# Transformer block: quantised product and feed-forward, cross-attention, mixture of experts

A Trainium2 kernel in raw Bass, and a series of changes to it. Each change is traced through the code, then its result is given.

Five instruction queues cooperate through named semaphores: the sync engine issues DMA loads and transposing DMAs, and the other four compute. The large buffers are views carved out of one `arena` tensor at fixed KiB offsets, so several names share bytes at different times, and eight PSUM banks are reused by index. Most matrix operands are split into a high and a low float16 half, and `product` sums three of their matmuls. The 33 feed-forward weight chunks pass through short rings (`raws`, `deq`, `wt`), with scaling, rounding and splitting shared among GpSimd, scalar and vector engines. Feed-forward activations are quantised with range parameters that `parameters` leaves in `aqp`, and the vector engine orders its own dependent steps through the counter `own`.

## The inputs

The reference program's inputs, by name, type and shape:

~~~text
x: float32 [2, 256, 512]
ctx_4096: float32 [2, 512, 512]
mask_1x1xSxS2_ff0: float32 [1, 1, 256, 512]
L0_xattn_x1_scale: float32 [1]
L0_xattn_x1_zp: float32 [1]
L0_xattn_x2_scale: float32 [1]
L0_xattn_x2_zp: float32 [1]
L0_ffn_w_gate: float32 [1376, 512]
L0_ffn_w_up: float32 [1376, 512]
L0_ffn_w_down: float32 [512, 1376]
L1_xattn_q_proj_w: float32 [4096, 512]
L1_xattn_k_proj_w: float32 [1024, 512]
L1_xattn_v_proj_w: float32 [1024, 512]
L1_xattn_o_proj_w: float32 [512, 4096]
L1_xattn_q_norm_w: float32 [128]
L1_xattn_k_norm_w: float32 [128]
L1_ffn_router_w: float32 [512, 16]
L1_ffn_router_b: float32 [16]
L1_ffn_router_bias: float32 [16]
L1_ffn_ew1: float32 [16, 512, 128]
L1_ffn_eb1: float32 [16, 128]
L1_ffn_ew2: float32 [16, 512, 128]
L1_ffn_eb2: float32 [16, 128]
L1_ffn_ew3: float32 [16, 128, 512]
L1_ffn_eb3: float32 [16, 512]
L1_ffn_sw1: float32 [512, 256]
L1_ffn_sb1: float32 [256]
L1_ffn_sw2: float32 [512, 256]
L1_ffn_sb2: float32 [256]
L1_ffn_sw3: float32 [256, 512]
L1_ffn_sb3: float32 [512]
~~~

## The kernel

This version passes the check below. Parts that the changes do not touch are left out, as marked.

~~~python
import concourse.bass as bass
from concourse import mybir
from contextlib import ExitStack
F32 = mybir.dt.float32
F16 = mybir.dt.float16
BF16 = mybir.dt.bfloat16
I32 = mybir.dt.int32
U16 = mybir.dt.uint16
ALU = mybir.AluOpType
ACT = mybir.ActivationFunctionType
AX = mybir.AxisListType
P = 128
B, SQ, D = 2, 256, 512
SKV = 512
TOK, KV = B * SQ, B * SKV
NT = TOK // P
KD = D // P
MT = KV // P
F = 1376
FT = (F + P - 1) // P
QB = 32
NCH = 3 * FT
H, HK, DH = 32, 8, 128
R = H // HK
NE, NS, INTER = 16, 2, 128
EX = NE + NS
EPS = 1e-5
MAGIC = 12582912.0
QMAX = 65535.0
TINY = 1e-12
SX = 16.0
SW = 64.0
SXW = SX * SW
SINT = 2.0 ** -8
SP = 1024.0
RAW = 7
DQ = 3
SB = 4
LATE = 5
KB = 4
KW = 4
WS = FT
ER = 3
SC = 8
class Chain:
    def __init__(self, eng, sem):
        self.eng, self.sem, self.n, self.k = eng, sem, 0, 0
    def mark(self, ins):
        ins.then_inc(self.sem, 1)
        self.n, self.k = self.n + 1, self.k + 1
        return self.n
    def link(self, ins):
        self.eng.wait_ge(self.sem, self.mark(ins))
    def wait(self, value):
        self.eng.wait_ge(self.sem, value)
    def loop(self, lo, hi, per, body):
        base, k = self.n, self.k
        with self.eng.Fori(lo, hi) as i:
# ... lines 59 to 62 left out
def expert_at(e):
    if not isinstance(e, int):
        return e + 1
    return 0 if e == 0 else 1 if e == EX - 1 else e + 1
def low_owner(n):
    return 0 if n >= FT + 2 and n % 2 == 0 else 1
def low_count(n):
    return sum(low_owner(m) == low_owner(n) for m in range(n + 1))
def plain_loop(eng, lo, hi, body):
    with eng.Fori(lo, hi) as i:
        body(i)
def wait_apart(eng, sem, value, there):
    if not isinstance(value, int):
        eng.compute_val(value)
        eng.wait_ge(*there)
    eng.wait_ge(sem, value)
def block_kernel(nc, x, ctx, ctx_t, quant_par, ident_in, ffn_w, kv_w, mask, norm_w, wq, wo,
                 router_w, router_b, moe_w, moe_b, moe_b3, tri_in, out):
    es = ExitStack()
    with es:
        arena = es.enter_context(nc.sbuf_tensor("arena", [P, 204 * 256], F32))
        def carve(kib, shape, dtype=F32):
            n = 1
            for s in shape:
                n *= s
            words = n if dtype in (F32, I32) else n // 2
            start = int(kib * 256)
            v = arena[:, start:start + words]
            if dtype != F32:
                v = v.bitcast(dtype)
            if len(shape) == 2:
                v = v.rearrange("p (a b) -> p a b", a=shape[0])
            if len(shape) == 3:
                v = v.rearrange("p (a b c) -> p a b c", a=shape[0], b=shape[1])
            return v
        xres = carve(0, (NT, D))
        xn = carve(8, (NT, D))
        xt = [carve(16, (KD, TOK), F16), carve(20, (KD, TOK), F16)]
        ct = [carve(24, (KD, KV), F16), carve(32, (KD, KV), F16)]
        kt = carve(40, (2 * HK, KV), F16)
        vv = [carve(72, (MT, HK * DH), F16), carve(88, (MT, HK * DH), F16)]
        ctx_t_raw = carve(88, (KD, KV))
        ctx_raw = carve(150, (MT, D))
        q2 = carve(166, (MT, D), BF16)
        q1 = carve(174, (NT, D), BF16)
        q1t = carve(178, (KD, TOK), BF16)
        wfx = carve(104, (WS, 2 * D), F16)
        wf = [wfx[:, :, 0:D], wfx[:, :, D:2 * D]]
        deq = carve(60, (DQ, D))
        wt = carve(66, (DQ, 2 * D), F16)
        kw_raw = carve(126, (KD, D))
        kw = [carve(134, (2, KD * D), F16), carve(142, (2, KD * D), F16)]
        up = carve(150, (FT, TOK))
        gate = carve(172, (FT, TOK))
        upq, gateq = carve(150, (FT, TOK), I32), carve(172, (FT, TOK), I32)
        s16 = carve(8, (SB, TOK), U16)
        og = [carve(150, (FT, TOK), F16), carve(161, (FT, TOK), F16)]
        raws = [carve(194 + 2 * i if i < 5 else 46 + 2 * i, (D,)) for i in range(RAW)]
        sq0 = carve(16, (2, D))
# ... lines 122 to 147 left out
        lg, score, masked = carve(156.5, (NT, NE)), carve(156.75, (NT, NE)), carve(157, (NT, NE))
        gmax, keep, kbig = carve(157.25, (NT, 4)), carve(157.5, (NT, 4)), carve(157.75, (NT, 4))
        lmax, lsum, linv = carve(158, (NT,)), carve(158.125, (NT,)), carve(158.25, (NT,))
        rank = carve(158.5, (NT, NE))
        second = carve(159.75, (NT, NE))
        order, top = carve(155.5 + 0.5, (NE,)), carve(156.25, (NT,))
        gts, gsc = carve(158.75, (NT, EX)), carve(159.25, (NT, EX))
        tri = carve(123, (NE, NE))
        rbb = carve(122.5, (2, NE))
        rt_a = carve(160, (NT, NE * NE))
        rt_b = carve(164, (NT, NE * NE))
        def small(name, shape, dtype=F32):
            return es.enter_context(nc.sbuf_tensor(name, [P] + list(shape), dtype))
        ident = small("ident", [P])
        identb = small("identb", [P], BF16)
        onesf = small("onesf", [P])
        ones = small("ones", [P], BF16)
        nh = small("nh", [16])
        par = small("par", [4])
        pc = small("pc", [8])
        st6 = small("st6", [NT, 6])
        mv = small("mv", [NT, 2])
        ve = small("ve", [NT])
        rs = small("rs", [NT])
        rq = small("rq", [NT])
        rsum = small("rsum", [NT])
        mm2 = small("mm2", [2, FT])
        ext = small("ext", [2])
        row2 = small("row2", [4])
        aqp = small("aqp", [5, 8])
        dsc = small("dsc", [SC, 16])
        dsi = small("dsi", [SC, 16])
        ss = small("ss", [2, R])
        rk = small("rk", [2, R])
        nw = small("nw", [2])
        nws = small("nws", [2])
        mneg = small("mneg", [R])
        den = small("den", [R])
        rden = small("rden", [R])
        mb = small("mb", [2, EX])
        mbs = small("mbs", [2, EX])
        warm = small("warm", [1])
        def one(v, i):
            return v[:, bass.ds(i, 1)].squeeze(1) if not isinstance(i, int) else v[:, i]
        def cols(v, a, n):
            return v[:, bass.ds(a, n)]
        ps = es.enter_context(nc.psum_tensor("ps", [P, 8, 512], F32))
        def bank(i):
            return one(ps, i)
        def hidden_bank(n, k):
            return bank(k + (KB if n == 0 else 0))
        def key_bank(u):
            return bank((0, 4, 5, 6)[u % KB])
        def quarters(v):
            return v.rearrange("p (a b) -> p a b", a=4)
        names = set()
        def sem(name):
            assert name not in names
            names.add(name)
            return es.enter_context(nc.semaphore(name))
# ... lines 208 to 250 left out
        def _(sp):
# ... lines 252 to 256 left out
            def sp_wait(s, value):
                wait_apart(sp, s, value, (in_x, 16))
# ... lines 259 to 264 left out
            def kw_load(c):
                if c >= 1:
                    sp.wait_ge(kw_lo, KD * c)
                sp.dma_start(kw_raw, kv_w[(c + 2) % KW]).then_inc(in_kw, 16)
# ... lines 269 to 280 left out
            def turn_k(u):
                c, m = u // MT, u % MT
                sp.wait_ge(k_lo, u + 1)
                sp.dma_start_transpose(kt[:, 2 * R * c:2 * R * (c + 1), m * P:(m + 1) * P],
                                       ks[:, u % 2].rearrange("p a b -> p (a b)")).then_inc(k_tr[u % 2], 16)
# ... lines 286 to 295 left out
            for i in range(DQ):
                sp.wait_ge(w_tr[i], 16 * ((NCH - 1 - i) // DQ + 1))
            for u in range(MT, 2 * MT - 2):
                turn_k(u)
# ... lines 300 to 311 left out
            def load_q(g):
                sp_wait(aw_lo, g * 8 - 4)
                src = wq[g] if isinstance(g, int) else wq[bass.ds(g, 1)].squeeze(0)
                sp.dma_start(aq_raw[:, 0], src).then_inc(in_aq, 16)
            def load_o(g):
                sp_wait(aw_lo, g * 8)
                src = wo[g] if isinstance(g, int) else wo[bass.ds(g, 1)].squeeze(0)
                sp.dma_start(ao_raw[:, 0], src).then_inc(in_ao, 16)
# ... lines 320 to 327 left out
            def load_experts(e):
                if e >= 1:
                    sp.wait_ge(in_me, 16 * e)
                sp.dma_start(me_raw[:, e], moe_w[expert_at(e)]).then_inc(in_me, 16)
            def four_turns(j, more=True, first=False):
                turn_p(j, 1)
                if first:
# ... lines 335 to 372 left out
        def _(g):
# ... lines 374 to 376 left out
            g.wait_ge(const_g, 1)
            def rstd(k, lo=0, hi=NT):
                g.wait_ge(var_ready, k + 1)
                g.tensor_tensor(rs[:, lo:hi], ve[:, lo:hi], nh[:, lo:hi], ALU.pow).then_inc(rstd_ready, 1)
            rstd(0)
            def ct_low(k):
                g.wait_ge(ct_hi, k + 1)
                g.tensor_tensor(ct[1][:, k], ctx_t_raw[:, k], ct[0][:, k], ALU.subtract).then_inc(ct_lo, 1)
            def kw_scale(c, k):
                if k == 0:
                    g.wait_ge(in_kw, 16 * (c + 1))
                g.tensor_scalar(kw_raw[:, k], kw_raw[:, k], SW, 1.0, ALU.mult, ALU.mult).then_inc(kw_sc, 1)
            def kw_low(c, k):
                g.wait_ge(kw_hi, KD * c + k + 1)
                g.tensor_tensor(kw[1][:, c % 2, k * D:(k + 1) * D], kw_raw[:, k], kw[0][:, c % 2, k * D:(k + 1) * D],
                                ALU.subtract).then_inc(kw_lo, 1)
            def kw_split(c):
                for k in range(KD):
                    kw_scale(c, k)
                for k in range(KD):
                    kw_low(c, k)
            def divide(n):
                g.wait_ge(w_inv, n // 2 + 1)
                v = raws[n % RAW].rearrange("p (a b) -> p a b", b=QB)
                s = one(dsi, n % SC).unsqueeze(2).broadcast_to([P, D // QB, QB])
                g.tensor_tensor(v, v, s, ALU.mult).then_inc(w_div, 1)
            def scale_back(n):
                g.wait_ge(w_rnd, n + 1)
                v = raws[n % RAW].rearrange("p (a b) -> p a b", b=QB)
                s = one(dsc, n % SC).unsqueeze(2).broadcast_to([P, D // QB, QB])
                if n >= DQ:
                    g.wait_ge(w_lo[low_owner(n - DQ)], low_count(n - DQ))
                g.tensor_tensor(deq[:, n % DQ].rearrange("p (a b) -> p a b", b=QB), v, s, ALU.mult).then_inc(w_deq, 1)
            def low(n):
                g.wait_ge(w_hi, n + 1)
                g.tensor_tensor(wt[:, n % DQ, D:2 * D], deq[:, n % DQ], wt[:, n % DQ, 0:D], ALU.subtract)\
                    .then_inc(w_lo[0], 1)
            def weights(n):
                if n + 2 < NCH and low_owner(n + 2) == 0:
                    low(n + 2)
                if n + 3 < NCH:
                    scale_back(n + 3)
                if n + 5 < NCH:
                    divide(n + 5)
            def v_low(u):
                g.wait_ge(v_cp, u + 1)
                c, m = u // MT, u % MT
                g.tensor_tensor(cols(vv[1][:, m], c * D, D), vf[c][:, u % 2], cols(vv[0][:, m], c * D, D),
                                ALU.subtract).then_inc(v_lo, 1)
            def k_pow(u):
                g.wait_ge(k_ms, u + 1)
                if u >= 2:
                    g.wait_ge(k_nm, u - 1)
                g.tensor_tensor(rk[:, u % 2], ss[:, u % 2], nh[:, 0:R], ALU.pow).then_inc(k_rs, 1)
            def k_low(u):
                g.wait_ge(k_hi, u + 1)
                g.tensor_tensor(ks[:, u % 2, :, DH:2 * DH], quarters(kn0[:, 0]), ks[:, u % 2, :, 0:DH],
                                ALU.subtract).then_inc(k_lo, 1)
            ct_low(0)
            for k in range(KD):
# ... lines 437 to 443 left out
            divide(1)
            v_low(0)
            for k in range(KD):
                kw_scale(1, k)
            divide(2)
            v_low(1)
            kw_low(1, 0)
            kw_low(1, 1)
            v_low(2)
            scale_back(0)
            kw_low(1, 2)
            kw_low(1, 3)
            v_low(3)
            scale_back(1)
            v_low(4)
            divide(3)
            v_low(5)
            v_low(6)
            scale_back(2)
            for u in range(MT - 1, MT + 1):
                v_low(u)
            divide(4)
            weights(0)
            for k in range(KD):
                kw_scale(2, k)
                if k < KD - 1:
                    weights(1 + k)
            for j in range(1, 5):
                weights(2 * j + 2)
                kw_low(2, j - 1)
                if j < 4:
                    weights(2 * j + 3)
                v_low(MT + j)
            for j in range(3):
                weights(2 * j + 11)
                if j == 2:
                    kw_scale(3, 0)
                    kw_scale(3, 1)
                weights(2 * j + 12)
                if j == 2:
                    kw_scale(3, 2)
                    kw_scale(3, 3)
                v_low(MT + 5 + j)
            for k in range(KD):
                weights(17 + k)
                kw_low(3, k)
            assert 17 + KD == 2 * FT - 1
            weights(2 * FT - 1)
            weights(2 * FT)
            for i in range(1, FT - 1):
                weights(2 * FT + i)
                u = i // 2 - 1
                if i % 2 and u >= 0:
                    k_pow(u)
                    if u >= 1:
                        k_low(u - 1)
            for u in range(4, 2 * MT):
# ... lines 501 to 503 left out
            def attention_split(g_, part, half, between=None):
# ... lines 505 to 514 left out
                for k, src, lo, hi in pieces:
                    g.wait_ge(aw_hi, g_ * 8 + part * 4 + k + 1)
                    g.tensor_tensor(lo, src, hi, ALU.subtract).then_inc(aw_lo, 1)
            def hidden_rstd(t):
                g.wait_ge(h_var, t + 1)
                g.tensor_tensor(rs[:, t:t + 1], ve[:, t:t + 1], nh[:, t:t + 1], ALU.pow).then_inc(h_rs, 1)
# ... lines 521 to 526 left out
            def q_pow(u):
                g.wait_ge(a_ms, u + 1)
                g.tensor_tensor(rk[:, 0], ss[:, 0], nh[:, 0:R], ALU.pow).then_inc(a_rs, 1)
            def attention_step(j, s, split=True):
                u = 4 * j + s
                if split:
# ... lines 533 to 548 left out
            def low_in(e, q):
                g.wait_ge(m_hi_in, e + 1)
                g.tensor_tensor(me[1][:, q, 0:2 * D], one(me_raw, e % ER)[:, 0:2 * D], me[0][:, q, 0:2 * D],
                                ALU.subtract).then_inc(m_lo_in, 1)
            def low_out(e, q):
                g.wait_ge(m_hi_out, e + 1)
                g.tensor_tensor(me[1][:, q, 2 * D:3 * D], one(me_raw, e % ER)[:, 2 * D:3 * D],
                                me[0][:, q, 2 * D:3 * D], ALU.subtract).then_inc(m_lo_out, 1)
            for s in range(1, 4):
                attention_step(HK - 1, s, False)
# ... lines 559 to 563 left out
            def expert_turn(j):
                for s in range(2):
                    low_in(2 * j + s, s)
                    low_out(2 * j + s - 1, 1 - s)
# ... lines 568 to 570 left out
        def _(a):
            def copy(out_, in_, scale=1.0, bias=0.0):
                return a.activation(out_, in_, ACT.Copy, scale=scale, bias=bias)
# ... lines 574 to 597 left out
            def hidden_high(n, scale):
                for k in range(KD):
                    a.wait_ge(xt_ps, KD * n + k + 1)
                    copy(xt[0][:, k], hidden_bank(n, k), scale).then_inc(xt_hi, 1)
            def round_weights(n):
                w = raws[n % RAW]
                a.wait_ge(w_div, n + 1)
                copy(w, w, SW, MAGIC).then_inc(w_mag, 1)
                a.wait_ge(w_mag, n + 1)
                copy(w, w, 1.0, -MAGIC).then_inc(w_rnd, 1)
            def v_out(u):
                c, m = u // MT, u % MT
# ... lines 610 to 615 left out
            def k_square(u):
                a.wait_ge(k_ps, u + 1)
                if u >= 2:
                    a.wait_ge(k_ms, u - 1)
                a.activation(sq0[:, u % 2], key_bank(u), ACT.Square).then_inc(k_sq, 1)
# ... lines 621 to 634 left out
            def weight_high(n):
                a.wait_ge(w_deq, n + 1)
                if n >= DQ:
                    a.wait_ge(w_tr[n % DQ], 16 * (n // DQ))
                copy(wt[:, n % DQ, 0:D], deq[:, n % DQ]).then_inc(w_hi, 1)
# ... lines 640 to 656 left out
            v_out(MT)
            def tile_out(n, dst):
                a.wait_ge(f_ps, n + 1)
                copy(dst[:, n % FT], bank(n % 2), aqp[:, 0, 4:5]).then_inc(f_cp, 1)
            def tile_turn(n, dst):
                weight_high(n + 2)
                if n + 4 < NCH:
                    round_weights(n + 4)
                tile_out(n, dst)
# ... lines 666 to 677 left out
            def gate_sigmoid(i):
                a.wait_ge(g_dq, i + 1)
                a.activation(sig[:, i % 2], gateq[:, i], ACT.Sigmoid, scale=aqp[:, 2, 3:4]).then_inc(own_a, 1)
                a.wait_ge(own_a, i + 1)
                copy(s16[:, i % SB], sig[:, i % 2], 65536.0).then_inc(s_y, 1)
            weight_high(2 * FT + 2)
            round_weights(2 * FT + 4)
            a.activation(warm[:, :], nh[:, 0:1], ACT.Sigmoid)
            a.wait_ge(par_ready, 3)
            a.wait_ge(v_lo, 2 * MT)
            for i in range(FT):
# ... lines 689 to 706 left out
            def attention_high(g_, part, k):
                n = g_ * 8 + part * 4 + k
                a.wait_ge(aw_sc, n + 1)
                copy(cols(one((aq, ao)[part][0], g_ % 2), k * D, D),
                     (aq_raw, ao_raw)[part][:, 0, k * D:(k + 1) * D]).then_inc(aw_hi, 1)
            def out_high(i):
                a.wait_ge(o_int, i + 1)
                copy(one(og[0], i), one(gateq, i), SINT).then_inc(o_hi, 1)
            out_high(0)
            out_high(1)
# ... lines 717 to 722 left out
            def tile_high(t):
                a.wait_ge(h_ps, t + 1)
                copy(xt[0][:, :, t * P:(t + 1) * P], quarters(bank(6 + t % 2)), SX).then_inc(h_hi, 1)
            def q_square(u):
                a.wait_ge(a_q, u + 1)
                a.activation(sqa[:, 0], bank(4), ACT.Square).then_inc(a_sq, 1)
            def q_high(u):
                a.wait_ge(a_qt, u + 1)
                copy(qt[0], quarters(bank(5)), nws[:, 0:1]).then_inc(a_qh, 1)
            def o_high(u):
                a.wait_ge(a_o, u + 1)
                copy(ot[0], quarters(bank(6)), 1.0 / SP).then_inc(a_oh, 1)
            def p_high(u, h):
                a.wait_ge(a_p, 4 * u + h + 1)
                if not isinstance(u, int) or u >= 1:
                    a.wait_ge(a_tr[h], 16 * u)
                copy(ph[:, h, 0], sc[:, h]).then_inc(a_ph, 1)
            def attention_step(j, s, split=True):
                u = 4 * j + s
                more = not isinstance(j, int) or u + 1 < HK * NT
# ... lines 743 to 774 left out
            def scale(e):
                wait_apart(a, in_me, (e + 1) * 16, (in_ctt, 16))
                copy(one(me_raw, e % ER), one(me_raw, e % ER), SW).then_inc(m_sc, 1)
            def high_in(e, q):
                if not isinstance(e, int) or e >= 2:
                    wait_apart(a, m_h, (e - 1) * 2, (in_ctt, 16))
                wait_apart(a, m_sc, e + 1, (in_ctt, 16))
                copy(me[0][:, q, 0:2 * D], one(me_raw, e % ER)[:, 0:2 * D]).then_inc(m_hi_in, 1)
            def high_out(e, q):
                if not isinstance(e, int) or e >= 2:
                    wait_apart(a, m_y, (e - 1) * NT, (in_ctt, 16))
                wait_apart(a, m_sc, e + 1, (in_ctt, 16))
                copy(me[0][:, q, 2 * D:3 * D], one(me_raw, e % ER)[:, 2 * D:3 * D]).then_inc(m_hi_out, 1)
# ... lines 788 to 809 left out
            def gates_out():
                a.wait_ge(g_t, 1)
                copy(gt[0:NE + 1, 0], bank(1)[0:NE + 1, :]).then_inc(g_c, 1)
# ... lines 813 to 838 left out
        def _(pe):
            def product(out_, lhs, rhs, first, last):
                pe.matmul(out_, lhs[0], rhs[0], start=first, stop=False)
                pe.matmul(out_, lhs[0], rhs[1], start=False, stop=False)
                return pe.matmul(out_, lhs[1], rhs[0], start=False, stop=last)
            pe.wait_ge(const_v, 2)
            pe.wait_ge(q1_ready, 1)
            for k in range(KD):
# ... lines 847 to 856 left out
            pe.wait_ge(q1t_ready, KD)
            for t in range(NT):
                for k in range(KD):
                    mm = pe.matmul(bank(2)[:, t:t + 1], q1t[:, k, t * P:(t + 1) * P], ones[:, 0:1],
                                   start=k == 0, stop=k == KD - 1)
            mm.then_inc(row_ps, 1)
            for t in range(NT):
                for k in range(KD):
                    mm = pe.matmul(bank((4, 5, 0, 1)[t]), q1t[:, k, t * P:(t + 1) * P], q2[:, t // 2 * KD + k],
                                   start=k == 0, stop=k == KD - 1)
                mm.then_inc(x1_ps, 1)
            def spread(k):
                pe.wait_ge(ext_ready, k + 1)
                pe.transpose(bank(7)[0:2, 0:P], ext[:, :], ident[:, :]).then_inc(ext_t, 1)
                pe.wait_ge(row_ready, k + 1)
                pe.matmul(bank(7)[:, P:P + 2], onesf[0:2, :], row2[0:2, 2:4], start=True, stop=True).then_inc(ext_b, 1)
            def hidden_transposes(n):
                pe.wait_ge(xn_ready, n + 1)
                for k in range(KD):
                    for t in range(NT):
                        mm = pe.transpose(hidden_bank(n, k)[:, t * P:(t + 1) * P], xn[:, t, k * P:(k + 1) * P], ident[:, :])
                    mm.then_inc(xt_ps, 1)
            def kv_product(c, m, dst):
                for k in range(KD):
                    lhs = [cols(h[:, k], m * P, P) for h in ct]
                    rhs = [cols(one(h, c), k * D, D) for h in kw]
                    mm = product(dst, lhs, rhs, k == 0, k == KD - 1)
                return mm
            def v_unit(u):
                c, m = u // MT, u % MT
                pe.wait_ge(kw_lo, KD * (c + 1))
                if u >= 2:
                    pe.wait_ge(v_cp, u - 1)
                kv_product(c, m, bank(2 + u % 2)).then_inc(v_ps, 1)
            def k_unit(u):
                c, m = u // MT, u % MT
                pe.wait_ge(kw_lo, KD * (KW // 2 + c + 1))
                if u >= KB:
                    pe.wait_ge(k_nm, u - KB + 1)
                kv_product(c, m, key_bank(u)).then_inc(k_ps, 1)
# ... lines 897 to 936 left out
            def down(i, t, first=False, last=False):
                lhs = [cols(one(h, i), t * P, P) for h in og]
                return product(bank(t), lhs, [one(h, i) for h in wf], first, last)
            def down_chunk(i, first=False):
                pe.wait_ge(o_lo, i + 1)
                for t in range(NT):
                    down(i, t, first)
            def down_tile(t):
                for i in range(FT - LATE, FT):
                    pe.wait_ge(o_lo, i + 1)
                    mm = down(i, t, last=i == FT - 1)
                mm.then_inc(d_ps, 1)
# ... lines 949 to 955 left out
            for i in range(DQ):
                pe.wait_ge(w_tr[i], 16 * ((NCH - 1 - i) // DQ + 1))
            pe.wait_ge(k_nm, 2 * MT - 3)
            down_chunk(0, first=True)
# ... lines 960 to 986 left out
            def scores(j, s):
# ... lines 988 to 992 left out
                for h in range(R):
# ... lines 994 to 997 left out
                    rhs = [cols(one(kt, 2 * (grp) + i), b * SKV, SKV) for i in range(2)]
                    product(bank(h), [w[:, h] for w in qt], rhs, True, True).then_inc(a_s, 1)
            def values(j, s):
                u, grp, b = 4 * j + s, j + s // 4, s % 4 // 2
# ... lines 1002 to 1066 left out
            def experts_out(e, q):
# ... lines 1068 to 1075 left out
                for t in range(NT):
# ... lines 1077 to 1082 left out
                    product(bank(4 + t), [h[:, q, t * P:(t + 1) * P] for h in ht],
                            [w[:, q, 2 * D:3 * D] for w in me], not biases, True).then_inc(m_y, 1)
            project(HK - 1, 2)
            values(HK - 1, 3)
# ... lines 1087 to 1113 left out
                for s in range(1, 3):
                    hidden(2 * j + s + 1, (s + 1) % 2)
                    experts_out(2 * j + s, s % 2)
            experts_out(EX - 1, 1)
        @block.vector
        def _(v):
            own = Chain(v, own_v)
            def tt(out_, x_, y_, op):
                return v.tensor_tensor(out_, x_, y_, op)
            def ts(out_, x_, s1, o1, s2=None, o2=ALU.bypass):
                return v.tensor_scalar(out_, x_, s1, s2, o1, o2)
            def stt(out_, x_, s_, y_, o1, o2):
                return v.scalar_tensor_tensor(out_, x_, s_, y_, o1, o2)
            def flat(w):
                return w.rearrange("p a b -> p (a b)")
            v.memset(onesf[:, :], 1.0).then_inc(const_v, 1)
            v.wait_ge(in_par, 48)
            v.tensor_copy(identb[:, :], ident[:, :]).then_inc(const_v, 1)
            own.link(tt(nws[:, 0:1], nw[:, 0:1], nw[:, 1:2], ALU.mult))
            ts(nws[:, 0:1], nws[:, 0:1], SW / DH ** 0.5, ALU.mult).then_inc(const_v, 1)
            inv1, inv2, w1, w2, s12, c1, c2, k1 = (pc[:, i:i + 1] for i in range(8))
            own.mark(v.reciprocal(pc[:, 0:2], par[:, 0:2]))
            own.mark(ts(pc[:, 2:4], par[:, 2:4], -1.0, ALU.mult, 128.0, ALU.add))
            own.link(tt(s12, par[:, 0:1], par[:, 1:2], ALU.mult))
            own.mark(tt(c1, s12, w1, ALU.mult))
            own.mark(tt(c2, s12, w2, ALU.mult))
            ts(k1, w1, float(D), ALU.mult).then_inc(q_consts, 1)
            v.wait_ge(q_consts, 1)
            def norm_var(lo=0, hi=NT):
                ts(ve[:, lo:hi], mv[:, lo:hi, 1], EPS, ALU.add).then_inc(var_ready, 1)
            def block_maxima(n):
                v.wait_ge(in_raw[n % 2], 16 * (n // 2 + 1))
                src = raws[n % RAW].rearrange("p (a b) -> p a b", b=QB)
                return own.mark(v.tensor_reduce(one(dsc, n % SC), src, AX.X, ALU.max, apply_absolute_value=True))
            def pair_scales(n):
                own.wait(own.n)
                at = (n - n % 2) % SC
                both = [flat(w[:, at:at + n % 2 + 1]) if n % 2 else w[:, at] for w in (dsc, dsi)]
                own.link(ts(both[0], both[0], SW / 7.0, ALU.mult, SW * TINY, ALU.max))
                v.reciprocal(both[1], both[0]).then_inc(w_inv, 1)
            def weight_low(n):
                v.wait_ge(w_hi, n + 1)
                tt(wt[:, n % DQ, D:2 * D], deq[:, n % DQ], wt[:, n % DQ, 0:D], ALU.subtract).then_inc(w_lo[1], 1)
            v.wait_ge(in_x, 16)
            for t in range(NT):
                own.mark(v.bn_stats(st6[:, t], xres[:, t]))
            own.wait(own.n)
            for t in range(NT):
                own.mark(v.bn_aggr(mv[:, t], st6[:, t]))
            own.wait(own.n)
            norm_var()
            v.wait_ge(rstd_ready, 1)
            own.link(ts(rq[:, :], rs[:, :], inv1, ALU.mult))
            for t in range(NT):
                own.mark(ts(xn[:, t], xres[:, t], mv[:, t, 0:1], ALU.subtract, rq[:, t:t + 1], ALU.mult))
            own.wait(own.n)
            own.link(ts(flat(xn), flat(xn), par[:, 2:3], ALU.add, MAGIC, ALU.add))
            own.link(ts(flat(xn), flat(xn), MAGIC, ALU.max, MAGIC + 255.0, ALU.min))
            ts(flat(q1), flat(xn), MAGIC + 128.0, ALU.subtract).then_inc(q1_ready, 1)
            for b in range(B):
                half = flat(ctx_raw[:, b * KD:(b + 1) * KD])
                v.wait_ge(ctx_scaled, b + 1)
                own.mark(ts(half, half, MAGIC, ALU.add, MAGIC, ALU.max))
            own.wait(own.n)
            for b in range(B):
                half = flat(ctx_raw[:, b * KD:(b + 1) * KD])
                ts(flat(q2[:, b * KD:(b + 1) * KD]), half, MAGIC + 255.0, ALU.min, MAGIC + 128.0, ALU.subtract)\
                    .then_inc(q2_ready, 1)
            for t in range(NT):
                v.wait_ge(col_ps, t // 2 + 1)
                stt(xres[:, t], bank(6 + t // 2), c1, xres[:, t], ALU.mult, ALU.add).then_inc(col_added, 1)
            v.wait_ge(row_ps, 1)
            own.link(ts(rsum[:, :], bank(2)[:, 0:NT], k1, ALU.add))
            ts(rsum[:, :], rsum[:, :], c2, ALU.mult).then_inc(row_terms, 1)
            for t in range(NT):
                v.wait_ge(row_added, t + 1)
                v.wait_ge(x1_ps, t + 1)
                own.link(stt(xres[:, t], bank((4, 5, 0, 1)[t]), s12, xres[:, t], ALU.mult, ALU.add))
                own.link(v.bn_stats(st6[:, t], xres[:, t]))
                own.link(v.bn_aggr(mv[:, t], st6[:, t]))
            norm_var()
            for n in range(4):
                block_maxima(n)
                if n % 2:
                    pair_scales(n)
            def normalise(k):
                v.wait_ge(rstd_ready, k + 1)
                for t in range(NT):
                    i = ts(xn[:, t], xres[:, t], mv[:, t, 0:1], ALU.subtract, rs[:, t:t + 1], ALU.mult)
                    if k != 1 and t == NT - 1:
                        i.then_inc(xn_ready, 1)
                    else:
                        own.mark(i)
            normalise(1)
            own.wait(own.n)
            def extrema(src, col):
                own.mark(v.tensor_reduce(mm2[:, 0, bass.ds(col, 1)], src, AX.X, ALU.max))
                own.mark(v.tensor_reduce(mm2[:, 1, bass.ds(col, 1)], src, AX.X, ALU.min, negate=True))
            for t in range(NT):
                extrema(xn[:, t], t)
            own.wait(own.n)
            def parameters(k, n, factor):
                v.tensor_reduce(ext[:, :], mm2[:, :, 0:n], AX.X, ALU.max).then_inc(ext_ready, 1)
                v.wait_ge(ext_t, k + 1)
                own.link(v.tensor_reduce(row2[0:2, 0:1], bank(7)[0:2, 0:P], AX.X, ALU.max))
                ts(row2[0:2, 2:4], ident[0:2, 0:2], row2[0:2, 0:1], ALU.mult).then_inc(row_ready, 1)
                v.wait_ge(ext_b, k + 1)
                yinv, lo, hi, s, s4, inv, z = (aqp[:, k, i:i + 1] for i in range(7))
                own.link(ts(ext[:, :], bank(7)[:, P:P + 2], 0.0, ALU.max, factor, ALU.mult))
                own.link(tt(s, ext[:, 0:1], ext[:, 1:2], ALU.add))
                own.link(ts(s, s, 1.0 / QMAX, ALU.mult, TINY, ALU.max))
                own.link(v.reciprocal(inv, s))
                own.mark(ts(s4, s, 4.0, ALU.mult))
                own.mark(ts(yinv, inv, factor, ALU.mult))
                own.link(ts(z, ext[:, 1:2], inv, ALU.mult, MAGIC, ALU.add))
                own.link(ts(z, z, MAGIC + QMAX, ALU.min, MAGIC, ALU.subtract))
                if k == 0:
                    own.link(ts(lo, z, -1.0, ALU.mult, MAGIC, ALU.add))
                    ts(hi, lo, QMAX, ALU.add).then_inc(par_ready, 1)
                else:
                    ts(hi, z, -1.0, ALU.mult, QMAX, ALU.add).then_inc(par_ready, 1)
                v.wait_ge(par_ready, k + 1)
            def clip(dst, k):
                return ts(dst, dst, aqp[:, k, 1:2], ALU.max, aqp[:, k, 2:3], ALU.min)
            parameters(0, NT, 1.0)
            own.link(ts(flat(xn), flat(xn), aqp[:, 0, 0:1], ALU.mult, MAGIC, ALU.add))
            own.link(clip(flat(xn), 0))
            ts(flat(xn), flat(xn), MAGIC, ALU.subtract, SINT, ALU.mult).then_inc(xn_ready, 1)
            def hidden_low(n, scale):
                for k in range(KD):
                    v.wait_ge(xt_hi, KD * n + k + 1)
                    stt(xt[1][:, k], hidden_bank(n, k), scale, xt[0][:, k], ALU.mult, ALU.subtract).then_inc(xt_lo, 1)
            hidden_low(0, 1.0)
            def k_mean(u):
                v.wait_ge(k_sq, u + 1)
                if u >= 2:
                    v.wait_ge(k_rs, u - 1)
                ms = one(ss, u % 2)
                own.link(v.tensor_reduce(ms, quarters(one(sq0, u % 2)), AX.X, ALU.add))
                ts(ms, ms, 1.0 / (DH * SX * SX), ALU.mult, EPS * SW * SW, ALU.add).then_inc(k_ms, 1)
            def weights(n, between=None):
                if n + 7 < NCH:
                    block_maxima(n + 7)
                if between:
                    between()
                if n + 2 < NCH and low_owner(n + 2) == 1:
                    weight_low(n + 2)
                if n + 7 < NCH and (n % 2 == 0 or n + 7 == NCH - 1):
                    pair_scales(n + 7)
            def integer(dst, src, k):
                return ts(dst, src, aqp[:, k, 0:1], ALU.mult, aqp[:, k, 2:3], ALU.min)
            def with_tiles(base, after):
# ... lines 1266 to 1270 left out
                after(FT - 1)
                own.wait(own.n)
            def up_after(i):
                v.wait_ge(f_cp, i + 1)
                extrema(one(up, i), i)
            def gate_after(i):
                v.wait_ge(f_cp, FT + i + 1)
                extrema(one(gate, i), i)
                integer(one(upq, i), one(up, i), 1).then_inc(u_q, 1)
# ... lines 1280 to 1290 left out
            def gate_front(i):
                integer(gateq[:, i], gate[:, i], 2).then_inc(g_dq, 1)
            def gated(i):
                v.wait_ge(s_y, i + 1)
                v.tensor_tensor_reduce(gate[:, i], s16[:, i % SB], gateq[:, i], 1.0, -3.0e38, ALU.mult, ALU.max,
                                       mm2[:, 0, i:i + 1]).then_inc(gs_done, 1)
            def least(i, done):
                v.wait_ge(done, i + 1)
                own.mark(v.tensor_reduce(mm2[:, 1, i:i + 1], gate[:, i], AX.X, ALU.min, negate=True))
# ... lines 1300 to 1310 left out
            for i in (FT - 2, FT - 1):
                gated(i)
                least(i, gs_done)
            own.wait(own.n)
            parameters(3, FT, aqp[:, 2, 7:8])
            own.link(tt(aqp[:, 3, 7:8], aqp[:, 3, 3:4], aqp[:, 1, 3:4], ALU.mult))
            def product_int(i):
                integer(gateq[:, i], gate[:, i], 3).then_inc(p_int, 1)
# ... lines 1319 to 1324 left out
            for i in range(FT):
# ... lines 1326 to 1329 left out
                least(i, p_done)
            own.wait(own.n)
            parameters(4, FT, aqp[:, 3, 7:8])
            def out_int(i):
                integer(gateq[:, i], gate[:, i], 4).then_inc(o_int, 1)
            def out_low(i):
                v.wait_ge(o_hi, i + 1)
                stt(og[1][:, i], gateq[:, i], SINT, og[0][:, i], ALU.mult, ALU.subtract).then_inc(o_lo, 1)
            out_int(0)
            out_int(1)
# ... lines 1340 to 1344 left out
            def tile_sum(t):
                v.wait_ge(d_ps, t + 1)
                stt(xres[:, t], bank(t), aqp[:, 4, 4:5], xres[:, t], ALU.mult, ALU.add).then_inc(h_out, 1)
                v.wait_ge(h_out, t + 1)
                own.link(v.bn_stats(st6[:, t], xres[:, t]))
                own.link(v.bn_aggr(mv[:, t], st6[:, t]))
                ts(ve[:, t:t + 1], mv[:, t, 1:2], EPS, ALU.add).then_inc(h_var, 1)
            def tile_norm(t):
                v.wait_ge(h_rs, t + 1)
                ts(xn[:, t], xres[:, t], mv[:, t, 0:1], ALU.subtract, rs[:, t:t + 1], ALU.mult).then_inc(h_nm, 1)
            def tile_low(t):
                v.wait_ge(h_hi, t + 1)
                piece = [w[:, :, t * P:(t + 1) * P] for w in xt]
                stt(piece[1], quarters(bank(6 + t % 2)), SX, piece[0], ALU.mult, ALU.subtract).then_inc(h_lo, 1)
            tile_sum(0)
            tile_norm(0)
# ... lines 1361 to 1366 left out
            def q_mean(u):
                v.wait_ge(a_sq, u + 1)
                own.link(v.tensor_reduce(ss[:, 0], quarters(sqa[:, 0]), AX.X, ALU.add))
                ts(ss[:, 0], ss[:, 0], 1.0 / DH, ALU.mult, EPS * SXW * SXW, ALU.add).then_inc(a_ms, 1)
# ... lines 1371 to 1376 left out
            def q_low(u):
                v.wait_ge(a_qh, u + 1)
                stt(qt[1], quarters(bank(5)), nws[:, 0:1], qt[0], ALU.mult, ALU.subtract).then_inc(a_ql, 1)
            def o_low(u):
                v.wait_ge(a_oh, u + 1)
                stt(ot[1], quarters(bank(6)), 1.0 / SP, ot[0], ALU.mult, ALU.subtract).then_inc(a_ol, 1)
            def add_out(j, s):
                t = s % 4
                v.wait_ge(a_y, 4 * j + s + 1)
                stt(xres[:, t], bank(7), 1.0 / SXW, xres[:, t], ALU.mult, ALU.add).then_inc(a_x, 1)
            def score_min(j, s, h):
                u, t = 4 * j + s, s % 4
# ... lines 1389 to 1393 left out
            def p_low(u, h):
                v.wait_ge(a_ph, 4 * u + h + 1)
                tt(ph[:, h, 1], sc[:, h], ph[:, h, 0], ALU.subtract).then_inc(a_pl, 1)
            def attention_step(j, s):
                u, t = 4 * j + s, s % 4
# ... lines 1399 to 1433 left out
            def four_steps(j):
                for s in range(1, 5):
                    attention_step(j, s)
# ... lines 1437 to 1441 left out
            own.link(ts(flat(rw_raw), flat(rw_raw), SW, ALU.mult))
            v.tensor_copy(flat(rw[0]), flat(rw_raw)).then_inc(r_ws, 1)
            v.wait_ge(r_ws, 1)
            tt(flat(rw[1]), flat(rw_raw), flat(rw[0]), ALU.subtract).then_inc(r_ws, 1)
            attention_step(HK - 1, 2)
            attention_step(HK - 1, 3)
            def stats(lo, hi):
                v.wait_ge(a_x, HK * NT - NT + hi)
                for t in range(lo, hi):
                    own.mark(v.bn_stats(st6[:, t], xres[:, t]))
            def variance(lo, hi):
                own.wait(own.n)
                for t in range(lo, hi):
                    own.mark(v.bn_aggr(mv[:, t], st6[:, t]))
                own.wait(own.n)
                norm_var(lo, hi)
            def expert_norm(k, lo, hi):
                v.wait_ge(rstd_ready, k + 1)
                for t in range(lo, hi):
                    ts(xn[:, t], xres[:, t], mv[:, t, 0:1], ALU.subtract, rs[:, t:t + 1], ALU.mult).then_inc(xe_ready, 1)
            def expert_low(t):
                v.wait_ge(xe_hi, t + 1)
                piece = [w[:, :, t * P:(t + 1) * P] for w in xt]
                stt(piece[1], quarters(bank(t)), SX, piece[0], ALU.mult, ALU.subtract).then_inc(xe_lo, 1)
# ... lines 1466 to 1498 left out
            def over(w, n):
                return w.unsqueeze(2).broadcast_to([P, NT, n])
# ... lines 1501 to 1525 left out
            def groups(w):
                return flat(w).rearrange("p (a b) -> p a b", b=4)
            def spread4(w):
                return flat(w).unsqueeze(2).broadcast_to([P, NT * 4, 4])
# ... lines 1530 to 1562 left out
def kernel(**inputs):
# ... lines 1564 to 1567 left out
    def rows(a, n):
        return a.reshape(n, P, -1).transpose(1, 0, 2)
    def every(a):
        return np.broadcast_to(a, (P,) + a.shape)
# ... lines 1572 to 1592 left out
    def first(shared, experts):
        return np.concatenate([shared.reshape(D, NS, INTER).transpose(1, 0, 2), experts])
# ... lines 1595 to 1607 left out
    for name, a in given.items():
        a = np.ascontiguousarray(a)
        arrays[f"in_{name}"] = a
        args[name] = nc.dram_tensor(f"in_{name}", a.shape, mybir.dt.from_np(a.dtype), kind="ExternalInput").ap()
    out = nc.dram_tensor("out_x", (P, NT, D), F32, kind="ExternalOutput").ap()
# ... lines 1613 to 1616 left out
~~~

## The check

Each version is built for the chip and then run in the instruction-level simulator with its race detector on. The run must end, and the outputs must be finite and agree with the reference within bounds. A version can fail by a data race (a PSUM bank conflict among them), a semaphore race, a deadlock, NaN or inf, wrong values, a read of memory that it has not written, or a refusal by the build. The simulator fills memory that was never written with NaN and refuses most reads of bytes that still belong to an earlier tile.

## Change 1, to the kernel above

~~~diff
--- before.py
+++ after.py
@@ -416,8 +416,8 @@
                     low(n + 2)
                 if n + 3 < NCH:
                     scale_back(n + 3)
-                if n + 5 < NCH:
-                    divide(n + 5)
+                if n + 4 < NCH:
+                    divide(n + 4)
             def v_low(u):
                 g.wait_ge(v_cp, u + 1)
                 c, m = u // MT, u % MT
@@ -456,13 +456,13 @@
             v_low(3)
             scale_back(1)
             v_low(4)
-            divide(3)
             v_low(5)
+            low(0)
             v_low(6)
             scale_back(2)
             for u in range(MT - 1, MT + 1):
                 v_low(u)
-            divide(4)
+            divide(3)
             weights(0)
             for k in range(KD):
                 kw_scale(2, k)
@@ -476,13 +476,7 @@
                 v_low(MT + j)
             for j in range(3):
                 weights(2 * j + 11)
-                if j == 2:
-                    kw_scale(3, 0)
-                    kw_scale(3, 1)
                 weights(2 * j + 12)
-                if j == 2:
-                    kw_scale(3, 2)
-                    kw_scale(3, 3)
                 v_low(MT + 5 + j)
             for k in range(KD):
                 weights(17 + k)
~~~

On GpSimd, `divide` now runs four tiles ahead instead of five, `low(0)` is issued before `scale_back(2)`, and the four `kw_scale(3, k)` calls are dropped. Two things are to be checked: whether every quarter of the last `kw_raw` chunk is still scaled and counted in `kw_sc`, and whether the increments of `w_lo[0]` and `w_lo[1]` match what `low_owner` and `low_count` assign.

`kw_scale(c, k)` scales quarter `k` of `kw_raw` in place and adds one to `kw_sc`; its `k == 0` call also waits for `in_kw` at 16·(c + 1). The diff deletes all four chunk-3 calls, and with them four increments and the wait for 64, while `kw_low(3, k)` still subtracts from `kw_raw[:, k]`. That is a fault, but it stands after `weights(17 + k)` in the queue, far behind the added `low(0)`.

FT is 11, so `low_owner(n)` returns 0 only for even n from 13 on, and `low_owner(0)` is 1. Tile 0's low half belongs to `weight_low` on the vector engine; `scale_back(3)` waits for it as `w_lo[1]` at `low_count(0)` = 1. `low(0)` makes GpSimd store the same difference into `wt[:, 0, D:2 * D]` and raise `w_lo[0]`.

Both stores wait only for `w_hi` at 1, and neither waits for the other. Two engines write the same bytes in no order, which is a data race. `w_lo[0]` also runs one ahead, so the wait of `scale_back(17)` for `low_count(14)` = 1 no longer shows that `low(14)` is done.

Verdict: it fails with a data race.

Result: the version failed with a data race.

~~~text
RaceCondition: Single-core race (core 0)
WRITE(arena) without proper synchronization with prior op WRITE(arena) which is Pool instruction #41, but this WRITE is only synchronized with Pool instructions through #39.
Prior Instruction I-686 :  PL TensorTensor wait:S[w_hi]>=1 out=[dt.float16@arena_set+34304:[[104448, 128], [1, 512]]] in=[dt.float32@arena_set+15360:[[52224, 128], [1, 512]], dt.float16@arena_set+33792:[[104448, 128], [1, 512]]] op=AluOpType.subtract  update:S[w_lo0]++1
Current Instruction I-5745 : DVE TensorTensor wait:S[w_hi]>=1 out=[dt.float16@arena_set+34304:[[104448, 128], [1, 512]]] in=[dt.float32@arena_set+15360:[[52224, 128], [1, 512]], dt.float16@arena_set+33792:[[104448, 128], [1, 512]]] op=AluOpType.subtract  update:S[w_lo1]++1
~~~

## Change 2, to the kernel above

~~~diff
--- before.py
+++ after.py
@@ -160,7 +160,6 @@
             return es.enter_context(nc.sbuf_tensor(name, [P] + list(shape), dtype))
         ident = small("ident", [P])
         identb = small("identb", [P], BF16)
-        onesf = small("onesf", [P])
         ones = small("ones", [P], BF16)
         nh = small("nh", [16])
         par = small("par", [4])
@@ -173,7 +172,9 @@
         rsum = small("rsum", [NT])
         mm2 = small("mm2", [2, FT])
         ext = small("ext", [2])
-        row2 = small("row2", [4])
+        row2 = small("row2", [1])
+        top_code = small("top_code", [1])
+        zero_code = small("zero_code", [1])
         aqp = small("aqp", [5, 8])
         dsc = small("dsc", [SC, 16])
         dsi = small("dsi", [SC, 16])
@@ -869,7 +870,8 @@
                 pe.wait_ge(ext_ready, k + 1)
                 pe.transpose(bank(7)[0:2, 0:P], ext[:, :], ident[:, :]).then_inc(ext_t, 1)
                 pe.wait_ge(row_ready, k + 1)
-                pe.matmul(bank(7)[:, P:P + 2], onesf[0:2, :], row2[0:2, 2:4], start=True, stop=True).then_inc(ext_b, 1)
+                pe.matmul(bank(7)[:, P:P + 2], row2[0:2, 0:1].broadcast_to([2, P]), ident[0:2, 0:2], start=True,
+                          stop=True).then_inc(ext_b, 1)
             def hidden_transposes(n):
                 pe.wait_ge(xn_ready, n + 1)
                 for k in range(KD):
@@ -1126,7 +1128,8 @@
                 return v.scalar_tensor_tensor(out_, x_, s_, y_, o1, o2)
             def flat(w):
                 return w.rearrange("p a b -> p (a b)")
-            v.memset(onesf[:, :], 1.0).then_inc(const_v, 1)
+            v.memset(top_code[:, :], MAGIC + QMAX).then_inc(const_v, 1)
+            own.mark(v.memset(zero_code[:, :], 0.0))
             v.wait_ge(in_par, 48)
             v.tensor_copy(identb[:, :], ident[:, :]).then_inc(const_v, 1)
             own.link(tt(nws[:, 0:1], nw[:, 0:1], nw[:, 1:2], ALU.mult))
@@ -1215,23 +1218,18 @@
             def parameters(k, n, factor):
                 v.tensor_reduce(ext[:, :], mm2[:, :, 0:n], AX.X, ALU.max).then_inc(ext_ready, 1)
                 v.wait_ge(ext_t, k + 1)
-                own.link(v.tensor_reduce(row2[0:2, 0:1], bank(7)[0:2, 0:P], AX.X, ALU.max))
-                ts(row2[0:2, 2:4], ident[0:2, 0:2], row2[0:2, 0:1], ALU.mult).then_inc(row_ready, 1)
+                v.tensor_reduce(row2[0:2, 0:1], bank(7)[0:2, 0:P], AX.X, ALU.max).then_inc(row_ready, 1)
                 v.wait_ge(ext_b, k + 1)
                 yinv, lo, hi, s, s4, inv, z = (aqp[:, k, i:i + 1] for i in range(7))
                 own.link(ts(ext[:, :], bank(7)[:, P:P + 2], 0.0, ALU.max, factor, ALU.mult))
                 own.link(tt(s, ext[:, 0:1], ext[:, 1:2], ALU.add))
                 own.link(ts(s, s, 1.0 / QMAX, ALU.mult, TINY, ALU.max))
                 own.link(v.reciprocal(inv, s))
+                own.link(ts(z, ext[:, 1:2], inv, ALU.mult, MAGIC, ALU.add))
+                own.mark(ts(yinv, inv, factor, ALU.mult))
                 own.mark(ts(s4, s, 4.0, ALU.mult))
-                own.mark(ts(yinv, inv, factor, ALU.mult))
-                own.link(ts(z, ext[:, 1:2], inv, ALU.mult, MAGIC, ALU.add))
-                own.link(ts(z, z, MAGIC + QMAX, ALU.min, MAGIC, ALU.subtract))
-                if k == 0:
-                    own.link(ts(lo, z, -1.0, ALU.mult, MAGIC, ALU.add))
-                    ts(hi, lo, QMAX, ALU.add).then_inc(par_ready, 1)
-                else:
-                    ts(hi, z, -1.0, ALU.mult, QMAX, ALU.add).then_inc(par_ready, 1)
+                stt(hi, top_code[:, :], z, zero_code[:, :], ALU.subtract, ALU.max).then_inc(par_ready, 1)
+                own.wait(own.n)
                 v.wait_ge(par_ready, k + 1)
             def clip(dst, k):
                 return ts(dst, dst, aqp[:, k, 1:2], ALU.max, aqp[:, k, 2:3], ALU.min)
~~~

The change drops `onesf`, broadcasts `row2` as the matmul's stationary operand, and makes `parameters` compute `hi` directly from `top_code`, `z` and `zero_code`, without `lo`. Two things are to be checked: whether columns 1 and 2 of `aqp[:, 0]` hold the bounds that `clip(flat(xn), 0)` applies to MAGIC-offset values, and whether the new matmul puts both entries of `row2` on all partitions of `bank(7)[:, P:P + 2]`.

`clip(flat(xn), 0)` is `ts(dst, dst, aqp[:, k, 1:2], ALU.max, aqp[:, k, 2:3], ALU.min)` with k = 0. After the diff, `parameters(0, NT, 1.0)` writes columns 0 (`yinv`), 2 (`hi`), 3 (`s`), 4 (`s4`), 5 (`inv`) and 6 (`z`). `lo` is still unpacked as column 1, but the line that stored it is deleted. This is the first call of `parameters`, and `clip` follows after one multiply-add, so the max takes its scalar from a column of `aqp` that holds nothing written.

Column 2 is wrong too: `top_code` minus `z` is QMAX minus the rounded zero point, at most 65535, while `xn` here sits near MAGIC = 12582912, so the min would flatten every element. The same instruction reads column 1 for its first operator, so the unwritten read is met before any flattened value is stored.

In the matmul, `out = lhsT.T @ rhs` gives entry (m, n) as the sum over k of `row2[k]` times `ident[k, n]`, which is `row2[n]` on all 128 partitions. That place holds.

Verdict: it reads memory that it has not written, or goes out of bounds.

Result: the version read memory that it had not written, or went out of bounds.

~~~text
RuntimeError: Attempt to read data for sbuf tensor aqp (id: 24) accessed memory that's uninitialized
~~~

## Change 3, to the kernel above

~~~diff
--- before.py
+++ after.py
@@ -103,6 +103,7 @@
         vv = [carve(72, (MT, HK * DH), F16), carve(88, (MT, HK * DH), F16)]
         ctx_t_raw = carve(88, (KD, KV))
         ctx_raw = carve(150, (MT, D))
+        xn_int = carve(8, (NT, D), I32)
         q2 = carve(166, (MT, D), BF16)
         q1 = carve(174, (NT, D), BF16)
         q1t = carve(178, (KD, TOK), BF16)
@@ -160,7 +161,6 @@
             return es.enter_context(nc.sbuf_tensor(name, [P] + list(shape), dtype))
         ident = small("ident", [P])
         identb = small("identb", [P], BF16)
-        onesf = small("onesf", [P])
         ones = small("ones", [P], BF16)
         nh = small("nh", [16])
         par = small("par", [4])
@@ -173,7 +173,9 @@
         rsum = small("rsum", [NT])
         mm2 = small("mm2", [2, FT])
         ext = small("ext", [2])
-        row2 = small("row2", [4])
+        row2 = small("row2", [1])
+        top_code = small("top_code", [1])
+        zero_code = small("zero_code", [1])
         aqp = small("aqp", [5, 8])
         dsc = small("dsc", [SC, 16])
         dsi = small("dsi", [SC, 16])
@@ -869,13 +871,15 @@
                 pe.wait_ge(ext_ready, k + 1)
                 pe.transpose(bank(7)[0:2, 0:P], ext[:, :], ident[:, :]).then_inc(ext_t, 1)
                 pe.wait_ge(row_ready, k + 1)
-                pe.matmul(bank(7)[:, P:P + 2], onesf[0:2, :], row2[0:2, 2:4], start=True, stop=True).then_inc(ext_b, 1)
+                pe.matmul(bank(7)[:, P:P + 2], row2[0:2, 0:1].broadcast_to([2, P]), ident[0:2, 0:2], start=True,
+                          stop=True).then_inc(ext_b, 1)
             def hidden_transposes(n):
-                pe.wait_ge(xn_ready, n + 1)
-                for k in range(KD):
-                    for t in range(NT):
+                for t in range(NT):
+                    pe.wait_ge(xn_ready, t + 1)
+                    for k in range(KD):
                         mm = pe.transpose(hidden_bank(n, k)[:, t * P:(t + 1) * P], xn[:, t, k * P:(k + 1) * P], ident[:, :])
-                    mm.then_inc(xt_ps, 1)
+                        if t == NT - 1:
+                            mm.then_inc(xt_ps, 1)
             def kv_product(c, m, dst):
                 for k in range(KD):
                     lhs = [cols(h[:, k], m * P, P) for h in ct]
@@ -1126,7 +1130,8 @@
                 return v.scalar_tensor_tensor(out_, x_, s_, y_, o1, o2)
             def flat(w):
                 return w.rearrange("p a b -> p (a b)")
-            v.memset(onesf[:, :], 1.0).then_inc(const_v, 1)
+            v.memset(top_code[:, :], MAGIC + QMAX).then_inc(const_v, 1)
+            own.mark(v.memset(zero_code[:, :], 0.0))
             v.wait_ge(in_par, 48)
             v.tensor_copy(identb[:, :], ident[:, :]).then_inc(const_v, 1)
             own.link(tt(nws[:, 0:1], nw[:, 0:1], nw[:, 1:2], ALU.mult))
@@ -1200,10 +1205,7 @@
                 v.wait_ge(rstd_ready, k + 1)
                 for t in range(NT):
                     i = ts(xn[:, t], xres[:, t], mv[:, t, 0:1], ALU.subtract, rs[:, t:t + 1], ALU.mult)
-                    if k != 1 and t == NT - 1:
-                        i.then_inc(xn_ready, 1)
-                    else:
-                        own.mark(i)
+                    own.mark(i)
             normalise(1)
             own.wait(own.n)
             def extrema(src, col):
@@ -1215,30 +1217,23 @@
             def parameters(k, n, factor):
                 v.tensor_reduce(ext[:, :], mm2[:, :, 0:n], AX.X, ALU.max).then_inc(ext_ready, 1)
                 v.wait_ge(ext_t, k + 1)
-                own.link(v.tensor_reduce(row2[0:2, 0:1], bank(7)[0:2, 0:P], AX.X, ALU.max))
-                ts(row2[0:2, 2:4], ident[0:2, 0:2], row2[0:2, 0:1], ALU.mult).then_inc(row_ready, 1)
+                v.tensor_reduce(row2[0:2, 0:1], bank(7)[0:2, 0:P], AX.X, ALU.max).then_inc(row_ready, 1)
                 v.wait_ge(ext_b, k + 1)
                 yinv, lo, hi, s, s4, inv, z = (aqp[:, k, i:i + 1] for i in range(7))
                 own.link(ts(ext[:, :], bank(7)[:, P:P + 2], 0.0, ALU.max, factor, ALU.mult))
                 own.link(tt(s, ext[:, 0:1], ext[:, 1:2], ALU.add))
                 own.link(ts(s, s, 1.0 / QMAX, ALU.mult, TINY, ALU.max))
                 own.link(v.reciprocal(inv, s))
+                own.link(ts(z, ext[:, 1:2], inv, ALU.mult, MAGIC, ALU.add))
+                own.mark(ts(yinv, inv, factor, ALU.mult))
                 own.mark(ts(s4, s, 4.0, ALU.mult))
-                own.mark(ts(yinv, inv, factor, ALU.mult))
-                own.link(ts(z, ext[:, 1:2], inv, ALU.mult, MAGIC, ALU.add))
-                own.link(ts(z, z, MAGIC + QMAX, ALU.min, MAGIC, ALU.subtract))
-                if k == 0:
-                    own.link(ts(lo, z, -1.0, ALU.mult, MAGIC, ALU.add))
-                    ts(hi, lo, QMAX, ALU.add).then_inc(par_ready, 1)
-                else:
-                    ts(hi, z, -1.0, ALU.mult, QMAX, ALU.add).then_inc(par_ready, 1)
+                stt(hi, top_code[:, :], z, zero_code[:, :], ALU.subtract, ALU.max).then_inc(par_ready, 1)
+                own.wait(own.n)
                 v.wait_ge(par_ready, k + 1)
-            def clip(dst, k):
-                return ts(dst, dst, aqp[:, k, 1:2], ALU.max, aqp[:, k, 2:3], ALU.min)
             parameters(0, NT, 1.0)
-            own.link(ts(flat(xn), flat(xn), aqp[:, 0, 0:1], ALU.mult, MAGIC, ALU.add))
-            own.link(clip(flat(xn), 0))
-            ts(flat(xn), flat(xn), MAGIC, ALU.subtract, SINT, ALU.mult).then_inc(xn_ready, 1)
+            for t in range(NT):
+                own.link(ts(xn_int[:, t], xn[:, t], aqp[:, 0, 0:1], ALU.mult, aqp[:, 0, 2:3], ALU.min))
+                ts(xn[:, t], xn_int[:, t], SINT, ALU.mult).then_inc(xn_ready, 1)
             def hidden_low(n, scale):
                 for k in range(KD):
                     v.wait_ge(xt_hi, KD * n + k + 1)
~~~

The change rewrites `parameters` around `top_code`, quantises `xn` per token tile through the int32 view `xn_int` instead of `clip`, and makes `hidden_transposes` run tile by tile. Two things are to be checked: whether each `xn_ready` and `xt_ps` count implies that the data its waiter reads is complete, and whether the `xn_int` write with only the upper bound `hi` yields the same integer codes.

`normalise` loses the branch that raised `xn_ready`, which `normalise(1)` did not take; the four `SINT` multiplies raise it, one per tile, each behind an `own.link` on its tile's `xn_int` write. The vector queue is strict FIFO by the Trainium skill's PSUM page, so count `t + 1` means tile t is final. `xt_ps` rises at `t == NT - 1`, once per k. That page has matmuls complete in program order, so count k + 1 means all four 128-column slices of bank k + 4 are written, which is what `hidden_high` copies.

In `parameters(0, NT, 1.0)` `factor` is 1.0, so `yinv` equals `inv`. `z` is MAGIC plus the rounded `ext[:, 1:2]` times `inv`; `hi` is QMAX minus that integer, exact below 2^24, and the max with 0 replaces the old cap of `z`.

No element of `xn` lies below minus `ext[:, 1:2]`, and rounding is monotone, so no code falls below the old `lo`: that bound never acted. `hi` is an integer, so the min commutes with rounding, which the int32 store performs as in `integer`. `xn_int` covers `xn` word for word.

Verdict: it passes the check.

Result: the version passed the check.

## Change 4, on top of change 3

~~~diff
--- before.py
+++ after.py
@@ -874,12 +874,11 @@
                 pe.matmul(bank(7)[:, P:P + 2], row2[0:2, 0:1].broadcast_to([2, P]), ident[0:2, 0:2], start=True,
                           stop=True).then_inc(ext_b, 1)
             def hidden_transposes(n):
-                for t in range(NT):
-                    pe.wait_ge(xn_ready, t + 1)
-                    for k in range(KD):
+                pe.wait_ge(xn_ready, n + 1)
+                for k in range(KD):
+                    for t in range(NT):
                         mm = pe.transpose(hidden_bank(n, k)[:, t * P:(t + 1) * P], xn[:, t, k * P:(k + 1) * P], ident[:, :])
-                        if t == NT - 1:
-                            mm.then_inc(xt_ps, 1)
+                    mm.then_inc(xt_ps, 1)
             def kv_product(c, m, dst):
                 for k in range(KD):
                     lhs = [cols(h[:, k], m * P, P) for h in ct]
@@ -1219,7 +1218,7 @@
                 v.wait_ge(ext_t, k + 1)
                 v.tensor_reduce(row2[0:2, 0:1], bank(7)[0:2, 0:P], AX.X, ALU.max).then_inc(row_ready, 1)
                 v.wait_ge(ext_b, k + 1)
-                yinv, lo, hi, s, s4, inv, z = (aqp[:, k, i:i + 1] for i in range(7))
+                yinv, hi, s, s4, inv, z = (aqp[:, k, i:i + 1] for i in (0, 2, 3, 4, 5, 6))
                 own.link(ts(ext[:, :], bank(7)[:, P:P + 2], 0.0, ALU.max, factor, ALU.mult))
                 own.link(tt(s, ext[:, 0:1], ext[:, 1:2], ALU.add))
                 own.link(ts(s, s, 1.0 / QMAX, ALU.mult, TINY, ALU.max))
~~~

The change returns `hidden_transposes` to one wait on `xn_ready` with the token loop innermost, and stops naming the `lo` column in `parameters`. Two things are to be checked: whether `xn_ready` at `n + 1` means that all `NT` tiles of `xn` are quantised before the transposes read them, and whether the index tuple maps `yinv`, `hi`, `s`, `s4`, `inv` and `z` to the `aqp` columns their readers use.

NT is 4, and the quantising loop runs per tile: `own.link(ts(xn_int[:, t], ...))`, then the `SINT` multiply into `xn[:, t]` with `then_inc(xn_ready, 1)`. Count 1 therefore covers tile 0 alone, and count 4 covers all of them. `hidden_transposes(0)` now waits once, for `n + 1` = 1, and then runs t = 0 to 3 inside k = 0.

The second transpose reads `xn[:, 1, 0:P]`. When the wait is met, the vector engine still has two writes of that tile ahead: the int32 codes through `xn_int[:, 1]`, which lies on the same words, and the multiply that turns them back into float32. No other wait stands between the first and second transposes. The tensor engine can transpose unquantised values or int32 bits taken as float32, so the read races with the vector writes, and tiles 2 and 3 are exposed likewise.

The tuple `(0, 2, 3, 4, 5, 6)` keeps `yinv` at 0, `hi` at 2, `s` at 3, `s4` at 4, `inv` at 5 and `z` at 6. `integer` reads columns 0 and 2 and `tile_out` column 4, so that place holds.

Verdict: it fails with a data race.

Result: the version failed with a data race.

~~~text
RaceCondition: Single-core race (core 0)
READ(arena) without proper synchronization with prior op WRITE(arena) which is DVE instruction #85, but this READ is only synchronized with DVE instructions through #83.
Prior Instruction I-5735 : DVE TensorScalarPtr wait:S[own_v]>=64 out=[dt.float32@arena_set+2560:[[52224, 128], [1, 512]]] in=[dt.int32@arena_set+2560:[[52224, 128], [1, 512]], 0.00390625] op0=AluOpType.mult reverse0=False op1=AluOpType.bypass reverse1=False apply_transpose=False is_tensor_scalar_addr=False is_scalar_tensor_tensor=False is_tensor_tensor_scan=False negate_second_output=False  update:S[xn_ready]++1
[cut]
~~~
